# A change to a kernel

A Trainium2 kernel in raw Bass for eight cores. Each change is traced through the code before it is run; then its result is given, and at the end why.

## The inputs

From the reference program:

~~~python
kernel_name = 'mk_seq_postln_d2_jaxref_1024_30f440'
~~~

The reference program's inputs, by name, type and shape, before any split over the cores:

~~~text
L0_attn_x: float32 [8, 2048, 1024]
L0_attn_Wi: float32 [128, 1024]
L0_attn_bi: float32 [128]
L0_attn_Ws: float32 [128, 1024]
L0_attn_bs: float32 [128]
L0_attn_Wo: float32 [1024, 128]
L0_attn_bo: float32 [1024]
L0_attn_A: float32 [128, 128]
L0_attn_B: float32 [128, 128]
L0_attn_C: float32 [128, 128]
L0_ffn_gate_w: float32 [8, 1024]
L0_ffn_gate_b: float32 [8]
L0_ffn_w1: float32 [8, 1024, 4096]
L0_ffn_b1: float32 [8, 4096]
L0_ffn_w2: float32 [8, 4096, 1024]
L0_ffn_b2: float32 [8, 1024]
L1_attn_Wk: float32 [1024, 1024]
L1_attn_Wq: float32 [1024, 1024]
L1_attn_Wv: float32 [1024, 1024]
L1_attn_Wu: float32 [1024, 1024]
L1_attn_kln_w: float32 [64]
L1_attn_kln_b: float32 [64]
L1_attn_qln_w: float32 [64]
L1_attn_qln_b: float32 [64]
L1_ffn_W_r: float32 [1024, 1024]
L1_ffn_W_k: float32 [1024, 1024]
L1_ffn_W_v: float32 [1024, 1024]
L1_ffn_mu_r: float32 [1024]
L1_ffn_mu_k: float32 [1024]
~~~

## The kernel

This version passes the check below. Parts that the changes do not touch are left out, as marked.

~~~python
import numpy as np
import concourse.bass as bass
import concourse.mybir as mybir
from concourse.bass_utils import run_bass_kernel_spmd
F32 = mybir.dt.float32
BF16 = mybir.dt.bfloat16
I32 = mybir.dt.int32
U32 = mybir.dt.uint32
AF = mybir.ActivationFunctionType
ALU = mybir.AluOpType
AX = mybir.AxisListType
T = 2048
D = 1024
NE = 8
HEADS = 16
TS = 512
EPS = 1e-5
HALF = 1024
NHALF = 256
COPIED = [k % 2 == 0 and (k // 2) % 8 != 7 for k in range(NHALF)]
NCOPY = sum(COPIED)
KIND = [[K for K in range(2 * NHALF) if COPIED[K % NHALF] == c] for c in (False, True)]
TURN = {K: i for kind in KIND for i, K in enumerate(kind)}
YW = 2560
BLOB = {}
_o = 0
for _n, _w in (("bi", 1), ("bs", 1), ("b1", 256), ("b2", 64), ("ident", 128), ("iota", 8),
               ("pj", 8), ("gb", 8), ("mur", 8), ("muk", 8), ("qlw", 1), ("qlb", 1),
               ("klw", 1), ("klb", 1), ("gw", 64), ("eps", 1)):
    BLOB[_n] = (_o, _o + _w)
    _o += _w
NBLOB = _o
BBLOB = {"ident": 0, "tri": 128, "ones": 256, "maskA": 384, "maskB": 512, "blk": 640}
def build():
    nc = bass.Bass("TRN2", target_bir_lowering=False)
    def din(name, shape, dtype=F32):
        return nc.dram_tensor(name, list(shape), dtype, kind="ExternalInput").ap()
    def scratch(name, shape, dtype):
        return nc.dram_tensor(name, list(shape), dtype).ap()
# ... lines 40 to 51 left out
    out_d = nc.dram_tensor("out", [T, D], F32, kind="ExternalOutput").ap()
# ... lines 53 to 60 left out
    def place(name, shape, dtype, off):
        per = int(np.prod(shape[1:])) * mybir.dt.size(dtype)
        assert off % 32 == 0 and off + per <= 212832, (name, off, per)
        return nc.alloc_sbuf_tensor_at(name, list(shape), dtype, offset=base + off)[:]
    HT, YT, XE, RG, SM = 0, 65536, 147456, 163840, 188416
    blob = place("blob_s", [128, NBLOB], F32, SM + 16384)
    bblob = place("bblob_s", [128, 768], BF16, SM + 18816)
    def cst(name):
        a, b = BLOB[name]
        return blob[:, a:b]
    def bcst(name):
        return bblob[:, BBLOB[name]:BBLOB[name] + 128]
    identF, identB = cst("ident"), bcst("ident")
    tanh_bf = place("tanh_bf", [128, T], BF16, SM)
    u_bf = place("u_bf", [128, T], BF16, SM + 4096)
# ... lines 76 to 80 left out
    AT = place("AT_s", [128, 128], BF16, SM + 22400)
    BT = place("BT_s", [128, 128], BF16, SM + 22656)
# ... lines 83 to 101 left out
    GT = HT + 49152
    def gtile(name, i, shape):
        return place(name, [128] + shape, F32, GT + 256 * i)
# ... lines 105 to 141 left out
    AO = 163904
# ... lines 143 to 150 left out
    PT = [place("PT%d" % i, [128, 1024], BF16, 196672 + 2048 * i) for i in range(3)]
# ... lines 152 to 159 left out
    x3 = place("x3", [128, 16, D], F32, 32768)
    x3T = place("x3T", [128, 8, 2050], BF16, 98304)
    WkB = place("WkB", [128, 8, D], BF16, 131104)
    WvfB = place("WvfB", [128, 8, D], BF16, 147488)
    x3b = place("x3b", [128, D], BF16, 196672)
    dmx = place("dmx", [128, 8, TS], BF16, AO)
    xr = place("xr", [128, 8, TS], BF16, AO + 8192)
    xk = place("xk", [128, 8, TS], BF16, AO + 16384)
    ka = place("ka", [128, 8, TS], BF16, AO + 24576)
    rg = place("rg", [128, 4, D], BF16, 0)
    zo = [place("zo%d" % i, [128, D], F32, 8192 + 4096 * i) for i in range(2)]
    krl = [place("krl%d" % i, [128, TS], BF16, 196672 + 2048 + 1024 * i) for i in range(2)]
    ps_all = nc.psum_tensor("ps_all", [128, 4096], F32).__enter__()[:]
    ps_bf = ps_all.bitcast(BF16)
    def bank(i, n=1):
        return ps_all[:, i * TS:(i + n) * TS]
    def sem(name):
        return nc.alloc_semaphore(name=name)
    def ge(eng, s, n):
        if n > 0:
            eng.wait_ge(s, n)
    bar = sem("bar")
    def barrier(eng, n):
        eng.drain().then_inc(bar, 1)
        eng.wait_ge(bar, 5 * n)
    def regs_ap(t, ap, reg):
        x = t.lower_ap(ap)
        return mybir.PhysicalAccessPattern(ap=x.ap, offset=x.offset, dtype=x.dtype,
                                           memref=x.memref, memsetref=x.memsetref,
                                           shape_register=reg, bass_ap=x.bass_ap)
    def held(t, out, lhsT, rhs, start, stop, reg=None, shared=False):
        mov = t.lower_ap(rhs) if reg is None else regs_ap(t, rhs, reg)
        dst = t.lower_ap(out) if reg is None else regs_ap(t, out, reg)
        inst = mybir.InstMatmult(
            start_tensor_calc=start, stop_tensor_calc=stop, is_transpose=False,
            is_fmap_onezero=False, is_weight_onezero=False, tile_size=(128, 128),
            tile_position=(0, 0), ldweights=False,
            bass_skip_group_check=shared, name=nc.get_next_instruction_name(),
            engine=mybir.EngineType.PE, ins=[mov, t.lower_ap(lhsT)], outs=[dst])
        return t.add_instruction(inst)
    def set_extents(t, move_cls, n0, n1, one_r):
        slots = [one_r] * 16
        slots[4], slots[12] = n0, n1
        ids = [nc.lookup_reg("%s" % r.name).reg_id for r in slots]
        word = [178, 16] + [0] * 10 + [1, 2, 0, 0, 0, 1] + [0] * 14 + ids + [0] * 16
        uses = [mybir.RegisterAccess(regref=r.name, dtype=mybir.dt.int32) for r in slots]
        t.add_instruction(move_cls(
            name=nc.get_next_instruction_name(), engine=mybir.EngineType.PE,
            ins=[uses[0], uses[4], uses[12]], outs=[], isa_opcode=178, instr=word, verify=True,
            op_name="MoveShape", ant_isa_is_sequencer_only=True, shape_registers=[0, 1],
            dge=False, registers=uses))
    def free_address(eng, ins, value):
        head, last = ins.ins.outs[0].reg_ap_offset.rsplit("_", 1)
        for q in range(int(last) - 6, int(last) + 1):
            try:
                reg = nc.lookup_reg("%s_%d" % (head, q))
            except Exception:
                continue
            if reg.allocated:
                eng.free_register(type(value.val)("%s_%d" % (head, q), eng.engine))
# ... lines 220 to 242 left out
    def slot(K):
        return ring[COPIED[K % NHALF]][TURN[K] % 2]
    def wait_weights(t, K):
        t.wait_ge(wl[COPIED[K % NHALF]][TURN[K] % 2], 16 * (TURN[K] // 2 + 1))
    def wait_slot(eng, K):
        if TURN[K] >= 2:
            E, c = divmod(KIND[COPIED[K % NHALF]][TURN[K] - 2], 32)
            if c < 16:
                eng.wait_ge(hmm, 32 * E + 2 * c + 2)
            else:
                eng.wait_ge(ymm, 16 * E + c - 16 + 1)
    def first_two(P, copied):
        return [K for K in KIND[copied] if K // NHALF == P][:2]
    def cnt3(s, n):
        return (n - s + 2) // 3
    def tensor_program(t):
        def c_chunk(n):
            lo = n * TS
            cb = bank(6 + n % 2)
            t.matmul(cb, BT, u_bf[:, lo:lo + TS], start=True, stop=True)
            if n == 0:
                t.matmul(cb[:, 1:TS], AT, sp_bf[:, 0:TS - 1], start=False,
                         stop=True, skip_group_check=True).then_inc(mmc, 1)
            else:
                t.matmul(cb, AT, sp_bf[:, lo - 1:lo + TS - 1], start=False,
                         stop=True, skip_group_check=True).then_inc(mmc, 1)
        t.wait_ge(wsm, 96)
        for nt in range(4):
            lo = nt * TS
            t.wait_ge(xtl[nt], 16)
            ge(t, evu, nt - 1)
            for dk in range(8):
                mm = t.matmul(bank(nt % 2), WiB[:, dk, :], xTb[:, dk, lo:lo + TS],
                              start=(dk == 0), stop=(dk == 7))
            mm.then_inc(mmu, 1)
            ge(t, evs, nt - 1)
            ge(t, evb, nt - 1)
            for dk in range(8):
                mm = t.matmul(bank(2 + nt % 2), WsB[:, dk, :], xTb[:, dk, lo:lo + TS],
                              start=(dk == 0), stop=(dk == 7))
            mm.then_inc(mms, 1)
# ... lines 284 to 296 left out
        def scan_step(s):
            n = s // TS
            t.wait_ge(act, s)
            t.matmul(bank(6 + n % 2)[:, s % TS:s % TS + 1], AT, tanh_bf[:, s - 1:s],
                     start=False, stop=True, skip_group_check=True).then_inc(spe, 1)
        def route(P):
            t.wait_ge(stt, P + 1)
            for tt in range(8):
                n = 8 * P + tt
                lo = tt * 128
                ge(t, zev, n - 1)
                for j in range(2):
                    mm = t.matmul(bank(2 * (tt % 2) + j), state[P][:, lo:lo + 128],
                                  Mw[:, j * TS:(j + 1) * TS], start=True, stop=True)
                mm.then_inc(atm, 1)
            t.wait_ge(zev, 8 * P + 8)
            def gate_mm(tt):
                t.wait_ge(tev, 8 * P + tt + 1)
                for dk in range(8):
                    mm = t.matmul(bank(4)[:, tt * 8:tt * 8 + 8], x1T[tt % 2][:, dk, :],
                                  cst("gw")[:, dk * 8:dk * 8 + 8],
                                  start=(dk == 0), stop=(dk == 7))
                mm.then_inc(gmm, 1)
# ... lines 320 to 342 left out
        def experts(P):
            step = [HALF]
            def hook(w):
                if P == 0 and w % 4 == 3:
                    scan_step(step[0])
                    step[0] += 1
            def xe_tile(E, j):
                J = 8 * E + j
                t.wait_ge(xg[j % 4], 16 * (J // 4 + 1))
                ge(t, xel, J - 1)
                ps = ps_bf[:, (2 + j % 2) * D:(3 + j % 2) * D]
                for dk in range(8):
                    mm = t.transpose(ps[:, dk * 128:(dk + 1) * 128],
                                     xst[:, j % 4, dk * 128:(dk + 1) * 128], identB)
                mm.then_inc(xtp, 1)
            for j in range(8):
                xe_tile(8 * P, j)
            for e in range(8):
                E = 8 * P + e
# ... lines 362 to 387 left out
                for ob in range(8):
                    ge(t, yev, 2 * (8 * E + ob - 1))
                    y_ps = bank(4 if ob % 2 == 0 else 0, 2)
                    for hb in range(32):
# ... lines 392 to 403 left out
                        w += 1
                        if hb == 19 and e < 7:
                            xe_tile(E + 1, ob)
        def tail(P):
            for j in range(16):
                if j >= 2:
                    t.wait_ge(yca if j % 2 == 0 else ycv, 8 * P + j // 2)
                ps = bank(2 * (j % 2), 2)
                for ob in range(8):
                    mm = t.transpose(ps[:, ob * 128:(ob + 1) * 128],
                                     yT[:, ob, j * 128:(j + 1) * 128], identF)
                mm.then_inc(ttr, 1)
# ... lines 416 to 432 left out
    def scalar_program(a):
        off0, off1 = a.alloc_register("off0"), a.alloc_register("off1")
        a.wait_ge(cl, 32)
        for nt in range(4):
            lo = nt * TS
            a.wait_ge(evs, nt + 1)
            a.activation(sp_bf[:, lo:lo + TS], bank(2 + nt % 2), AF.Identity,
                         bias=cst("bs")).then_inc(evb, 1)
        a.wait_ge(mmM, 1)
        a.activation(Mw, bank(4, 2), AF.Copy).then_inc(evM, 1)
        a.wait_ge(mmc, 2)
        def scan_step(s):
            if s > 0:
                a.wait_ge(spe, s)
            a.activation(tanh_bf[:, s:s + 1], bank(6 + (s // TS) % 2)[:, s % TS:s % TS + 1],
                         AF.Tanh).then_inc(act, 1)
        for s in range(HALF):
            scan_step(s)
        def route(P):
            a.wait_ge(zag, 8 * (P + 1))
            a.activation(lnv, mv[:, :, 1], AF.Ln, bias=cst("eps")).then_inc(lvl, 1)
            a.wait_ge(lvl, P + 1)
            a.activation(rstd, lnv, AF.Exp, scale=-0.5).then_inc(lrs, 1)
# ... lines 456 to 465 left out
        def evict(n, tt):
            a.wait_ge(ttx, n + 1)
            ge(a, gmm, n - 1)
            a.activation(x1T[tt % 2].rearrange("p a b -> p (a b)"), bank(2 * (tt % 2), 2),
                         AF.Copy).then_inc(tev, 1)
        def experts(P):
            step = [HALF]
            def steps(k):
                if P == 0:
                    for _ in range(k):
                        scan_step(step[0])
                        step[0] += 1
            for e in range(8):
                E = 8 * P + e
# ... lines 480 to 486 left out
                for ob in range(8):
                    steps(8)
                    y_ps = bank(4 if ob % 2 == 0 else 0, 2)
                    b2 = cst("b2")[:, e * 8 + ob:e * 8 + ob + 1]
                    a.wait_ge(ymm, 16 * E + 2 * ob + 2)
                    ge(a, yev, 16 * E + 2 * ob)
                    cp = a.activation(yT[:, ob, bass.ds(s0, TS)], y_ps[:, 0:TS], AF.Identity,
                                      bias=b2)
                    cp.then_inc(yev, 1)
                    free_address(a, cp, s0)
                    a.wait_ge(yev, 16 * E + 2 * ob + 1)
                    cp = a.activation(yT[:, ob, bass.ds(s1, TS)], y_ps[:, TS:1024],
                                      AF.Identity, bias=b2)
                    cp.then_inc(yev, 1)
                    free_address(a, cp, s1)
                a.free_register(s0.val)
                a.free_register(s1.val)
        def tail(P):
            for j in range(0, 16, 2):
                J = 16 * P + j
                a.wait_ge(ttr, J + 1)
                ge(a, yst[J % 3], 16 * (J // 3))
                a.activation(ysb[J % 3], bank(0, 2), AF.Copy).then_inc(yca, 1)
        def comb(n):
            b = n % 2 if n >= 8 else 0
            a.wait_ge(cva, n + 1)
            a.activation(lnv[:, 0:1], mv[:, 0, 1:2], AF.Ln, bias=cst("eps")).then_inc(clg, 1)
            a.wait_ge(clg, n + 1)
            a.activation(rstd[:, 0:1], lnv[:, 0:1], AF.Exp, scale=-0.5).then_inc(crs, 1)
            a.wait_ge(cnm, n + 1)
            a.activation(cX1[b], cX1[b], AF.Identity, bias=nmr[:, 0:1],
                         scale=rstd[:, 0:1]).then_inc(cx2, 1)
# ... lines 519 to 535 left out
    def vector_program(v):
        v.memset(bank(4, 2), 0.0).then_inc(pz, 1)
        v.wait_ge(cl, 32)
        for nt in range(4):
            lo = nt * TS
            v.wait_ge(mmu, nt + 1)
            v.tensor_scalar_add(u_bf[:, lo:lo + TS], bank(nt % 2), cst("bi")).then_inc(evu, 1)
            v.wait_ge(mms, nt + 1)
            v.tensor_scalar_add(spf[nt // 2][:, lo % HALF:lo % HALF + TS], bank(2 + nt % 2),
                                cst("bs")).then_inc(evs, 1)
        v.wait_ge(evs, 4)
        def route(P):
# ... lines 548 to 551 left out
            for tt in range(8):
# ... lines 553 to 555 left out
                v.tensor_tensor(z8[:, tt, :], bank(2 * (tt % 2), 2), xt[tt % 2],
                                ALU.add).then_inc(zev, 1)
                v.wait_ge(zev, n + 1)
                v.bn_stats(bnst[:, tt, 0, :], z8[:, tt, 0:TS]).then_inc(zst, 1)
# ... lines 560 to 564 left out
            v.wait_ge(zag, 8 * (P + 1))
            v.scalar_tensor_tensor(nmr, mv[:, :, 0], -1.0, rstd, ALU.mult,
                                   ALU.mult).then_inc(lnm, 1)
            for tt in range(8):
                v.wait_ge(x1r, 8 * P + tt + 1)
                v.tensor_copy(out=x1b[:, tt, :], in_=z8[:, tt, :]).then_inc(x1c, 1)
            k = [28 * P]
            def nxt(ins):
                ins.then_inc(gch, 1)
                k[0] += 1
                v.wait_ge(gch, k[0])
            v.wait_ge(gmm, 8 * (P + 1))
            gb3 = cst("gb").rearrange("p (o e) -> p o e", o=1).to_broadcast([128, 8, 8])
            io3 = cst("iota").rearrange("p (o e) -> p o e", o=1).to_broadcast([128, 8, 8])
            lgp = bank(4)[:, 0:64].rearrange("p (t e) -> p t e", t=8)
            nxt(v.tensor_tensor(lg, lgp, gb3, ALU.add))
            nxt(v.reduce_max(grmx, lg, AX.X))
            nxt(v.tensor_tensor(lg, lg, grmx.to_broadcast([128, 8, 8]), ALU.subtract))
            v.wait_ge(gex, P + 1)
            nxt(v.reduce_sum(gsum, pp, AX.X))
            nxt(v.reciprocal(grec, gsum))
            nxt(v.tensor_tensor(pp, pp, grec.to_broadcast([128, 8, 8]), ALU.mult))
            for tt in range(8):
                v.max(top8[:, tt, :], pp[:, tt, :])
            nxt(v.drain())
            for tt in range(8):
                v.max_index(idx8[:, tt, :], top8[:, tt, :], pp[:, tt, :])
            v.tensor_copy(out=g12[:, P], in_=top8[:, :, 0:2])
            nxt(v.drain())
            nxt(v.tensor_copy(out=idf, in_=idx8[:, :, 0:2]))
            for q in range(2):
                v.tensor_tensor(oh[q], io3, idf[:, :, q:q + 1].to_broadcast([128, 8, 8]),
                                ALU.is_equal)
            nxt(v.drain())
            nxt(v.tensor_tensor(msk, oh[0], oh[1], ALU.add))
            nxt(v.memset(cum[:, 0, :], 0.0))
            v.tensor_copy(out=mskb, in_=msk.rearrange("p t e -> p (t e)"))
            for tt in range(8):
                v.wait_ge(gch, k[0])
                v.tensor_tensor(cum[:, tt + 1, :], cum[:, tt, :], msk[:, tt, :],
                                ALU.add).then_inc(ntr, 1)
                v.wait_ge(ntr, 9 * P + tt + 1)
            v.tensor_copy(out=cumb, in_=cum.rearrange("p t e -> p (t e)"))
            nxt(v.drain())
            v.wait_ge(rmm, P + 1)
            v.tensor_copy(out=rk, in_=bank(5)[:, 0:64].rearrange("p (t e) -> p t e", t=8))
            v.tensor_copy(out=ncnt, in_=bank(5)[:, 64:72])
            nxt(v.drain())
            nxt(v.tensor_tensor_scan(scum, ncnt, ncnt, 0.0, ALU.add, ALU.bypass))
            nxt(v.tensor_sub(sexc, scum, ncnt))
            nxt(v.tensor_scalar(tab2[:, 0, :], ncnt, 0.5, 0.25, ALU.mult, ALU.add))
            nxt(v.tensor_copy(out=half, in_=tab2[:, 0, :]))
            nxt(v.tensor_copy(out=tab2[:, 0, :], in_=half))
# ... lines 618 to 620 left out
            v.tensor_copy(out=tabf[:, 2, :], in_=sexc)
            nxt(v.drain())
            nxt(v.tensor_tensor(tab2[:, 1, :], sexc, tabf[:, 0, :], ALU.add))
            nxt(v.tensor_scalar_min(tabf[:, 3, :], tab2[:, 1, :], 2048.0))
            v.tensor_copy(out=ntab[:, P], in_=tabf)
            nxt(v.tensor_tensor(rkt, rk, sexc.rearrange("p (o e) -> p o e", o=1).to_broadcast(
                [128, 8, 8]), ALU.add))
            for q in range(2):
                v.wait_ge(gch, k[0])
                nxt(v.tensor_tensor(prod, oh[q], rkt, ALU.mult))
                v.reduce_sum(posf[:, q, :], prod, AX.X)
                v.drain()
            pj = cst("pj").rearrange("p (o j) -> p o j", o=1)
            for w in range(2):
                v.tensor_tensor(gixf[:, :, 4 * w:4 * w + 4],
                                pj[:, :, 0:4].to_broadcast([128, 8, 4]),
                                tabf[:, 2 + w, :].rearrange("p (e o) -> p e o", o=1).to_broadcast(
                                    [128, 8, 4]), ALU.add)
            nxt(v.drain())
            nxt(v.tensor_scalar_min(gixf, gixf, 2047.0))
            v.tensor_copy(out=gidx, in_=gixf)
            v.drain().then_inc(x1c, 1)
            v.wait_ge(x1c, 9 * (P + 1))
            v.tensor_copy(out=rpos[:, P], in_=posf.rearrange("p a b -> p (a b)"))
            v.drain().then_inc(gfin, 1)
            v.drain().then_inc(ntr, 1)
        def experts(P):
            def xe_tile(E, j):
                v.wait_ge(xtp, 8 * E + j + 1)
                v.tensor_copy(out=xeT[:, :, j * 128:(j + 1) * 128],
                              in_=ps_bf[:, (2 + j % 2) * D:(3 + j % 2) * D].rearrange(
                                  "p (c q) -> p c q", c=8)).then_inc(xel, 1)
            for j in range(8):
                xe_tile(8 * P, j)
            for e in range(8):
                E = 8 * P + e
                for hb in range(32):
                    v.wait_ge(hmm, 32 * E + hb + 1)
                    v.tensor_scalar(hT[:, hb, :], bank(2 if hb % 2 == 0 else 0, 2),
                                    cst("b1")[:, e * 32 + hb:e * 32 + hb + 1], 0.0,
                                    ALU.add, ALU.max).then_inc(hev, 1)
                if P == 1:
                    comb(e)
# ... lines 664 to 666 left out
        def tail(P):
            for j in range(1, 16, 2):
                J = 16 * P + j
                v.wait_ge(ttr, J + 1)
                ge(v, yst[J % 3], 16 * (J // 3))
                v.tensor_copy(out=ysb[J % 3], in_=bank(2, 2)).then_inc(ycv, 1)
        def comb(n):
# ... lines 674 to 677 left out
            v.wait_ge(gxl[b], 16 * (k + 1))
            v.scalar_tensor_tensor(cX1[b], cY1[b], g12[:, n // 8, i, 0:1], cX1[b], ALU.mult,
                                   ALU.add).then_inc(cz, 1)
            v.wait_ge(cz, 2 * n + 1)
            v.scalar_tensor_tensor(cX1[b], cY2[b], g12[:, n // 8, i, 1:2], cX1[b], ALU.mult,
                                   ALU.add).then_inc(cz, 1)
            v.wait_ge(cz, 2 * n + 2)
            v.bn_stats(bnst[:, 0, 0, :], cX1[b][:, 0:TS]).then_inc(cst_, 1)
# ... lines 686 to 690 left out
            v.wait_ge(cva, n + 1)
            v.scalar_tensor_tensor(nmr[:, 0:1], mv[:, 0, 0:1], -1.0, rstd[:, 0:1], ALU.mult,
                                   ALU.mult).then_inc(cnm, 1)
            v.wait_ge(cx2, n + 1)
            if n >= 8:
# ... lines 696 to 716 left out
    def sync_program(s):
# ... lines 718 to 720 left out
        def load_copy(K):
            wait_slot(s, K)
            i = TURN[K] % NCOPY
            if K < NHALF:
                s.wait_ge(cw[i % 4], 16 * (i // 4 + 1))
            s.dma_start(out=slot(K), in_=wb_d[i]).then_inc(wl[1][TURN[K] % 2], 16)
# ... lines 727 to 739 left out
        def experts(P):
            for e in range(8):
                E = 8 * P + e
                for c in range(32):
                    if c == 8 and P == 1:
                        if e > 0:
                            comb_store(e - 1)
                        comb_load(e)
                    K = 32 * E + c
                    if COPIED[K % NHALF] and K not in first_two(P, True):
                        load_copy(K)
            if P == 1:
                comb_store(7)
        def tail(P):
            for j in range(16):
                J = 16 * P + j
                s.wait_ge(yca if j % 2 == 0 else ycv, 8 * P + j // 2 + 1)
                s.dma_start(out=ys_d[P][j * 128:(j + 1) * 128, :],
                            in_=ysb[J % 3]).then_inc(yst[J % 3], 16)
            for i in range(3):
                s.wait_ge(yst[i], 16 * cnt3(i, 16 * (P + 1)))
        def comb_load(n):
            b = n % 2 if n >= 8 else 0
            k = n if n < 8 else (n - 8) // 2 + (8 if b == 0 else 0)
            ge(s, x2s[b], 16 * k)
            s.dma_start(out=cX1[b], in_=x1_d[n * 128:(n + 1) * 128, :]).then_inc(gxl[b], 16)
        def comb_store(n):
            b = n % 2 if n >= 8 else 0
            s.wait_ge(cx2, n + 1)
            s.wait_ge(cxb, n + 1)
            s.dma_start(out=x2_d[n * 128:(n + 1) * 128, :], in_=cX1[b]).then_inc(x2s[b], 16)
            s.dma_start(out=x2b_d[n * 128:(n + 1) * 128, :], in_=cXb[b]).then_inc(x2bs[b], 16)
# ... lines 772 to 800 left out
    def gpsimd_program(g):
        for dst, src in ((WiB, wi_d), (WsB, ws_d), (AT, at_d), (BT, bt_d), (Cb, c_d),
                         (WoB, wo_d)):
            if dst is WiB or dst is WsB:
                dst = dst.rearrange("p a b -> p (a b)")
            g.dma_start(out=dst, in_=src).then_inc(wsm, 16)
        for nt in range(4):
            g.dma_start(out=xTb[:, :, nt * TS:(nt + 1) * TS],
                        in_=xT_d[:, nt * TS:(nt + 1) * TS].rearrange(
                            "(c p) t -> p c t", p=128)).then_inc(xtl[nt], 16)
        def cast(i):
            if i >= 4:
                g.wait_ge(cw[i % 4], 16 * (i // 4))
            g.dma_start(out=wb_d[i], in_=w_d[KIND[True][i]]).then_inc(cw[i % 4], 16)
        def load_cast(K):
            wait_slot(g, K)
            g.dma_start(out=slot(K), in_=w_d[K % NHALF]).then_inc(wl[0][TURN[K] % 2], 16)
        def route(P):
            g.wait_ge(bol, 16 * (P + 1))
            for tt in range(8):
                n = 8 * P + tt
                g.wait_ge(xld[tt % 2], 16 * (n // 2 + 1))
                g.tensor_tensor(out=xt[tt % 2], in0=xt[tt % 2], in1=bo_bc,
                                op=ALU.add).then_inc(xbo, 1)
            g.wait_ge(gfin, P + 1)
            for tt in range(8):
# ... lines 827 to 833 left out
        def gather(n):
            b = n % 2 if n >= 8 else 0
            ge(g, cz, 2 * n - (2 if n > 8 else 0))
            for q, dst in ((0, cY1[b]), (1, cY2[b])):
                g.indirect_dma_start(
                    out=dst, out_offset=None, in_=ys_d[n // 8][:, :],
                    in_offset=bass.IndirectOffsetOnAxis(
                        ap=rpos[:, n // 8, q * 8 + n % 8:q * 8 + n % 8 + 1],
                        axis=0)).then_inc(gyl[b], 16)
        def rows(E, j):
            P, e = E // 8, E % 8
            J = 8 * E + j
            ge(g, xtp, J - 3)
            g.indirect_dma_start(
                out=xst[:, j % 4, :], out_offset=None, in_=xs_d[P][:, :],
                in_offset=bass.IndirectOffsetOnAxis(ap=gidx[:, e, j:j + 1],
                                                    axis=0)).then_inc(xg[j % 4], 16)
        def experts(P):
            for j in range(8):
                rows(8 * P, j)
            for e in range(8):
                E = 8 * P + e
                for c in range(32):
                    K = 32 * E + c
                    if not COPIED[K % NHALF] and K not in first_two(P, False):
                        load_cast(K)
                    if c == 3 and e < 7:
                        for j in range(4):
                            rows(E + 1, j)
                    if c == 7 and P == 1:
                        gather(e)
                    if c in (23, 25, 27, 29) and e < 7:
                        rows(E + 1, (c - 15) // 2)
        for K in first_two(0, False):
# ... lines 868 to 900 left out
    x3r = sem("x3_ready"); x3t = sem("x3_transposed"); x3ea = sem("x3T_act"); x3ed = sem("x3T_dve")
    dmr = sem("diff_ready"); xrr = sem("xr_ready"); xkr = sem("xk_ready")
    frm = sem("r_mm"); fre = sem("r_ready"); fkm = sem("k_mm"); fkr = sem("k_relu")
    fke = sem("k_ready"); fvm = sem("fv_mm"); fz = sem("z4_gated"); fz2 = sem("z4_made")
    f4s = sem("z4_stats"); f4a = sem("z4_aggr"); f4l = sem("l4_log"); f4r = sem("l4_rstd")
    f4n = sem("l4_nmr"); fo = sem("out_ready"); fst = [sem("fst0"), sem("fst1")]
    AIDX = [(qt, c) for qt in range(16) for c in range(qt // 4 + 1)]
    UNITS = []
# ... lines 909 to 911 left out
    XC = []
    for u_ in UNITS:
        XC.append((XC[-1] if XC else 0) + (2 if u_[2] else 1))
    NX = XC[-1]
    J_END = [max(i for i, u in enumerate(UNITS) if u[0] == j_) for j_ in range(4)]
    def xcount(U):
        return NX * (U // 20) + XC[U % 20]
    def first_slot(m):
        return range(2 * (m - 12), 2 * (m - 11)) if 12 <= m < 32 else range(0)
    def a_bank(h, i):
        return (6 if h % 8 == 0 else 0) + i % 2
    def a_slot(i):
        return range(40 * i // 16, 40 * (i + 1) // 16) if i < 16 else range(0)
    def layer1_tensor(t):
# ... lines 926 to 938 left out
        def var_mm(m):
            t.wait_ge(sqd, m + 1)
            ge(t, rsd, m - 1)
            t.matmul(bank(4 + m % 2), bcst("blk"), sqb[m % 2], start=True,
                     stop=True).then_inc(vvm, 1)
# ... lines 944 to 978 left out
        def a_rows(h):
            t.wait_ge(mcr, h + 1)
            t.transpose(bank(0)[0:16, 0:128], mcol, identF).then_inc(mtr, 1)
        def s_unit(h, i):
            U = 20 * h + i
# ... lines 984 to 1000 left out
        def pv_unit(h, i):
            U = 20 * h + i
# ... lines 1003 to 1018 left out
                t.wait_ge(nrd, 32)
                t.wait_ge(xpd, 8 * NX)
                t.wait_ge(mlr, 8)
            project(hf)
            a_rows(8 * hf)
            for h in range(8 * hf, 8 * hf + 8):
                more = h % 8 != 7
                for i in range(20):
                    s_unit(h, i)
                    if more:
                        for x in a_slot(i):
                            a_chunk(h + 1, x)
                        if i == 17:
                            a_rows(h + 1)
                    if i > 0:
                        pv_unit(h, i - 1)
                pv_unit(h, 19)
        t.wait_ge(wul, 16)
        t.wait_ge(nrd, 64)
        t.wait_ge(xpd, 16 * NX)
        def x3_transpose(tt):
            t.wait_ge(x3r, tt + 1)
            if tt >= 2:
                t.wait_ge(x3ea if tt % 2 == 0 else x3ed, tt // 2)
            ps = bank(4 + 2 * (tt % 2), 2)
            for c in range(8):
                mm = t.transpose(ps[:, c * 128:(c + 1) * 128], x3[:, tt, c * 128:(c + 1) * 128],
                                 identF)
            mm.then_inc(x3t, 1)
        for tt in range(16):
            ge(t, zwd, tt - 1)
            for j in range(2):
                for g in range(8):
                    mm = t.matmul(bank(2 * (tt % 2) + j), aoT[:, g, tt * 128:(tt + 1) * 128],
                                  WuB[:, g, j * TS:(j + 1) * TS],
                                  start=(g == 0), stop=(g == 7))
            mm.then_inc(wum, 1)
            if tt >= 2:
                x3_transpose(tt - 2)
        x3_transpose(14)
        x3_transpose(15)
        t.wait_ge(x3ea, 8)
        t.wait_ge(x3ed, 8)
        t.wait_ge(wrl, 16)
        t.wait_ge(wkl, 16)
        t.wait_ge(wvfl, 16)
        for b in range(4):
            t.wait_ge(xrr, b + 1)
            for i in range(4):
                n = 4 * b + i
                if i < 2:
                    ge(t, fz, 4 * b + i - 1 if b > 0 else 0)
                    ge(t, fz, 4 * b)
                t.wait_ge(zwd, 16)
                ge(t, fre, n - 1)
                for j in range(2):
                    for c in range(8):
                        mm = t.matmul(bank(2 * (i % 2) + j), xr[:, c, i * 128:(i + 1) * 128],
                                      WrB[:, c, j * TS:(j + 1) * TS],
                                      start=(c == 0), stop=(c == 7))
                mm.then_inc(frm, 1)
            t.wait_ge(xkr, b + 1)
            for cp in range(8):
                ge(t, fke, 8 * b + cp - 1)
                for c in range(8):
                    mm = t.matmul(bank(4 + cp % 2), WkB[:, c, cp * 128:(cp + 1) * 128],
                                  xk[:, c, :], start=(c == 0), stop=(c == 7))
                mm.then_inc(fkm, 1)
            t.wait_ge(fke, 8 * (b + 1))
            t.wait_ge(fre, 4 * (b + 1))
            for i in range(4):
                n = 4 * b + i
                ge(t, fz, n - 1)
                for j in range(2):
                    for c in range(8):
                        mm = t.matmul(bank(2 * (i % 2) + j), ka[:, c, i * 128:(i + 1) * 128],
                                      WvfB[:, c, j * TS:(j + 1) * TS],
                                      start=(c == 0), stop=(c == 7))
                mm.then_inc(fvm, 1)
    def layer1_scalar(a):
        for tt in range(0, 16, 2):
            a.wait_ge(vmm, tt + 1)
            a.activation(Vg[:, tt, :, 0:64], bank(0, 2).rearrange("p (h s) -> p h s", s=64),
                         AF.Copy).then_inc(vea, 1)
        def rstd_of(m):
            a.wait_ge(vvm, m + 1)
            a.activation(bank(4 + m % 2), bank(4 + m % 2), AF.Ln,
                         bias=cst("eps")).then_inc(lnd, 1)
            a.wait_ge(lnd, m + 1)
            ge(a, qnr, m - 1)
            a.activation(rsb[m % 2], bank(4 + m % 2), AF.Exp, scale=-0.5).then_inc(rsd, 1)
        def project(hf):
            for m in range(32 * hf, 32 * hf + 32):
                a.wait_ge(pmm, m + 1)
                ge(a, vvm, m - 1)
                a.activation(sqb[m % 2], bank(m % 4), AF.Square).then_inc(sqd, 1)
                if m > 32 * hf:
                    rstd_of(m - 1)
            rstd_of(32 * hf + 31)
        def recip(h, j):
            jj = 4 * h + j
            a.wait_ge(pvd, 20 * h + J_END[j] + 1)
            ge(a, nrd, jj)
            a.activation(rl[0:64, :], bank(6 + jj % 2)[64:128, :], AF.Ln).then_inc(rcl, 1)
            a.wait_ge(rcl, jj + 1)
            a.activation(rl[0:64, :], rl[0:64, :], AF.Exp, scale=-1.0).then_inc(rcd, 1)
        for hf in range(2):
            project(hf)
            for h in range(8 * hf, 8 * hf + 8):
                for i, (j, k0, diag) in enumerate(UNITS):
                    U = 20 * h + i
                    if i == 2 and h % 8 != 0:
                        recip(h - 1, 3)
                    if i - 3 in J_END:
                        recip(h, J_END.index(i - 3))
                    sb = 2 + 2 * (U % 2)
                    a.wait_ge(smm, U + 1)
                    ge(a, pvd, U - 2)
                    if diag:
                        for x in range(2):
                            c0 = (k0 + x - 4 * j) * 128
                            a.activation(PT[U % 3][:, x * TS + c0:(x + 1) * TS],
                                         bank(sb + x)[:, c0:TS], AF.Exp).then_inc(xpd, 1)
                    else:
                        a.activation(PT[U % 3], bank(sb, 2), AF.Exp).then_inc(xpd, 1)
            recip(8 * hf + 7, 3)
        def apply3(tt):
            i = tt % 8
            a.wait_ge(z3a, tt + 1)
            ge(a, l3n, tt - 7)
            a.activation(lnv[:, i:i + 1], mv[:, i, 1:2], AF.Ln, bias=cst("eps")).then_inc(l3l, 1)
            a.wait_ge(l3l, tt + 1)
            a.activation(rstd[:, i:i + 1], lnv[:, i:i + 1], AF.Exp, scale=-0.5).then_inc(l3r, 1)
            a.wait_ge(l3n, tt + 1)
            a.activation(x3[:, tt, :], x3[:, tt, :], AF.Identity, bias=nmr[:, i:i + 1],
                         scale=rstd[:, i:i + 1]).then_inc(x3r, 1)
        def evict3(tt):
            a.wait_ge(x3t, tt + 1)
            a.activation(x3T[:, :, 1 + tt * 128:1 + (tt + 1) * 128],
                         bank(4 + 2 * (tt % 2), 2).rearrange("p (c q) -> p c q", c=8),
                         AF.Copy).then_inc(x3ea, 1)
        for tt in range(16):
            apply3(tt)
            if tt >= 2 and tt % 2 == 0:
                evict3(tt - 2)
        evict3(14)
        def apply4(n):
            i = n % 2
            a.wait_ge(f4a, n + 1)
            a.activation(lnv[:, i:i + 1], mv[:, i, 1:2], AF.Ln, bias=cst("eps")).then_inc(f4l, 1)
            a.wait_ge(f4l, n + 1)
            a.activation(rstd[:, i:i + 1], lnv[:, i:i + 1], AF.Exp, scale=-0.5).then_inc(f4r, 1)
            a.wait_ge(f4n, n + 1)
            a.activation(zo[i], zo[i], AF.Identity, bias=nmr[:, i:i + 1],
                         scale=rstd[:, i:i + 1]).then_inc(fo, 1)
        for b in range(4):
            for i in range(4):
                n = 4 * b + i
                a.wait_ge(frm, n + 1)
                ge(a, fz, n - 3)
                a.activation(rg[:, i, :], bank(2 * (i % 2), 2), AF.Sigmoid).then_inc(fre, 1)
            for cp in range(8):
                a.wait_ge(fkm, 8 * b + cp + 1)
                ge(a, fke, 8 * b + cp - 1)
                a.activation(krl[cp % 2], bank(4 + cp % 2), AF.Relu).then_inc(fkr, 1)
            for i in range(4):
                apply4(4 * b + i)
    def layer1_vector(v):
        v.tensor_scalar_mul(cst("qlw"), cst("qlw"), 0.125).then_inc(qsc, 1)
        v.tensor_scalar_mul(cst("qlb"), cst("qlb"), 0.125).then_inc(qsc, 1)
        v.memset(mch, -3.0e38).then_inc(mcs, 1)
        v.wait_ge(mcs, 1)
        v.wait_ge(qsc, 2)
        for tt in range(1, 16, 2):
            v.wait_ge(vmm, tt + 1)
            v.tensor_copy(out=Vg[:, tt, :, 0:64],
                          in_=bank(2, 2).rearrange("p (h s) -> p h s", s=64)).then_inc(ved, 1)
        def centre(sl):
            p = sl % 2
            w3 = wst[p].rearrange("p a (h s) -> p (a h) s", s=64)
            v.wait_ge(wsl[p], 16 * (sl // 2 + 1))
            ge(v, wcm, sl)
            v.reduce_sum(wsum.rearrange("p (a o) -> p a o", o=1), w3, AX.X).then_inc(wcs, 1)
            v.wait_ge(wcs, sl + 1)
            ge(v, wcd, sl - 1)
            v.tensor_scalar_mul(wmean[sl % 2], wsum, -1.0 / 64).then_inc(wcm, 1)
        def scale(m):
            which = (m // 4) % 2
            v.wait_ge(rsd, m + 1)
            ge(v, qkr, 2 * m - 2)
            v.scalar_tensor_tensor(qtmp[m % 2], bank(m % 4),
                                   cst("qlw" if which == 0 else "klw"), rsb[m % 2],
                                   ALU.mult, ALU.mult).then_inc(qnr, 1)
        def shift(m):
            sl, nt = m // 4, m % 4
            gi, which = (sl // 2) % 4, sl % 2
            dst = (Qh, Kh)[which][gi]
            bb = cst("qlb" if which == 0 else "klb")
            v.wait_ge(qnr, m + 1)
            for x in range(2):
                lo = 64 * x
                v.tensor_scalar_add(dst[x][0:64, nt * TS:(nt + 1) * TS],
                                    qtmp[m % 2][lo:lo + 64, :],
                                    bb[lo:lo + 64, :]).then_inc(qkr, 1)
        def project(hf):
            m0 = 32 * hf
            centre(8 * hf)
            centre(8 * hf + 1)
            for m in range(m0, m0 + 34):
                sl, nt = m // 4, m % 4
                if m < m0 + 32 and nt == 0 and sl % 8 != 0 and sl % 8 != 7:
                    centre(sl + 1)
                for i in first_slot(m - m0):
                    a_max(8 * hf, i)
                if m0 < m <= m0 + 32:
                    scale(m - 1)
                if m >= m0 + 2:
                    shift(m - 2)
        def a_max(h, i):
            qt, c = AIDX[i]
            a = 40 * h + i
            w = (qt % 4 + 1) * 128 if c == qt // 4 else TS
            v.wait_ge(amm, a + 1)
            v.reduce_max(mch[:, qt, c:c + 1], bank(a_bank(h, i))[:, 0:w], AX.X).then_inc(mxd, 1)
        def a_rowmax(h):
            v.wait_ge(mxd, 40 * (h + 1))
            ge(v, mtr, h)
            v.reduce_max(mcol, mch, AX.X).then_inc(mcr, 1)
        def a_rows(h):
            v.wait_ge(mtr, h + 1)
            ge(v, mdl, 32 * h)
            v.tensor_scalar_mul(mhi, bank(0)[0:16, 0:128], -1.0).then_inc(mhr, 1)
            v.wait_ge(mhr, h + 1)
            v.scalar_tensor_tensor(mlo, bank(0)[0:16, 0:128], -1.0, mhi, ALU.mult,
                                   ALU.subtract).then_inc(mlr, 1)
        def normalise(h, j):
            jj = 4 * h + j
            g, hl = h // 2, h % 2
            acc = bank(6 + jj % 2)
            v.wait_ge(pvd, 20 * h + J_END[j] + 1)
            v.wait_ge(rcd, jj + 1)
            v.tensor_tensor(aoT[hl * 64:(hl + 1) * 64, g, j * TS:(j + 1) * TS], acc[0:64, :],
                            rl[0:64, :], ALU.mult).then_inc(nrd, 1)
        for hf in range(2):
            project(hf)
            a_rowmax(8 * hf)
            a_rows(8 * hf)
            for h in range(8 * hf, 8 * hf + 8):
                more = h % 8 != 7
                for i in range(20):
                    if more:
                        for x in a_slot(i):
                            a_max(h + 1, x)
                        if i == 16:
                            a_rowmax(h + 1)
                        if i == 17:
                            a_rows(h + 1)
                    if i == 3 and h % 8 != 0:
                        normalise(h - 1, 3)
                    if i - 4 in J_END:
                        normalise(h, J_END.index(i - 4))
            normalise(8 * hf + 7, 3)
        v.wait_ge(smm, 320)
        v.memset(x3T[:, :, 0:1], 0.0).then_inc(mcs, 1)
        def evict3(tt):
            v.wait_ge(x3t, tt + 1)
            v.tensor_copy(out=x3T[:, :, 1 + tt * 128:1 + (tt + 1) * 128],
                          in_=bank(4 + 2 * (tt % 2), 2).rearrange("p (c q) -> p c q",
                                                                  c=8)).then_inc(x3ed, 1)
        for tt in range(16):
            i = tt % 8
            v.wait_ge(wum, tt + 1)
            v.wait_ge(x2r[tt // 4], 64)
            v.tensor_tensor(x3[:, tt, :], bank(2 * (tt % 2), 2), x3[:, tt, :],
                            ALU.add).then_inc(zwd, 1)
            v.wait_ge(zwd, tt + 1)
            v.bn_stats(bnst[:, i, 0, :], x3[:, tt, 0:TS]).then_inc(z3s, 1)
            v.bn_stats(bnst[:, i, 1, :], x3[:, tt, TS:D]).then_inc(z3s, 1)
            v.wait_ge(z3s, 2 * tt + 2)
            v.bn_aggr(mv[:, i, :], bnst[:, i, :, :]).then_inc(z3a, 1)
            v.wait_ge(z3a, tt + 1)
            v.wait_ge(l3r, tt + 1)
            ge(v, x3r, tt - 7)
            v.scalar_tensor_tensor(nmr[:, i:i + 1], mv[:, i, 0:1], -1.0, rstd[:, i:i + 1],
                                   ALU.mult, ALU.mult).then_inc(l3n, 1)
            if tt >= 3 and tt % 2 == 1:
                evict3(tt - 2)
        evict3(15)
        v.wait_ge(x3ed, 8)
        v.wait_ge(x3ea, 8)
        v.wait_ge(mcs, 2)
        for b in range(4):
            lo = b * TS
            v.wait_ge(dmr, b + 1)
            ge(v, frm, 4 * b)
            for c in range(8):
                op = v.scalar_tensor_tensor(xr[:, c, :], dmx[:, c, :], cst("mur")[:, c:c + 1],
                                            x3T[:, c, lo:lo + TS], ALU.mult, ALU.add)
            v.drain().then_inc(xrr, 1)
            ge(v, fkm, 8 * b)
            for c in range(8):
                op = v.scalar_tensor_tensor(xk[:, c, :], dmx[:, c, :], cst("muk")[:, c:c + 1],
                                            x3T[:, c, lo:lo + TS], ALU.mult, ALU.add)
            v.drain().then_inc(xkr, 1)
            ge(v, fvm, 4 * b)
            for cp in range(8):
                v.wait_ge(fkr, 8 * b + cp + 1)
                v.tensor_tensor(ka[:, cp, :], krl[cp % 2], bank(4 + cp % 2),
                                ALU.mult).then_inc(fke, 1)
            for i in range(4):
                n = 4 * b + i
                k = n % 2
                v.wait_ge(fvm, n + 1)
                v.wait_ge(fre, n + 1)
                ge(v, fst[k], 16 * (n // 2))
                v.tensor_tensor(zo[k], bank(2 * (i % 2), 2), rg[:, i, :],
                                ALU.mult).then_inc(fz, 1)
                v.wait_ge(fz, n + 1)
                v.tensor_tensor(zo[k], zo[k], x3[:, n, :], ALU.add).then_inc(fz2, 1)
                v.wait_ge(fz2, n + 1)
                v.bn_stats(bnst[:, k, 0, :], zo[k][:, 0:TS]).then_inc(f4s, 1)
                v.bn_stats(bnst[:, k, 1, :], zo[k][:, TS:D]).then_inc(f4s, 1)
                v.wait_ge(f4s, 2 * n + 2)
                ge(v, fo, n - 1)
                v.bn_aggr(mv[:, k, :], bnst[:, k, :, :]).then_inc(f4a, 1)
                v.wait_ge(f4a, n + 1)
                v.wait_ge(f4r, n + 1)
                v.scalar_tensor_tensor(nmr[:, k:k + 1], mv[:, k, 0:1], -1.0, rstd[:, k:k + 1],
                                       ALU.mult, ALU.mult).then_inc(f4n, 1)
    def layer1_sync(s):
        for i in range(4):
            s.dma_start_transpose(out=xT2[:, :, i * TS:(i + 1) * TS],
                                  in_=x2b_d[i * TS:(i + 1) * TS, :]).then_inc(x2l[i], 16)
        for sl in range(16):
            ge(s, wcd, sl - 1)
            if sl == 8:
                s.wait_ge(pmm, 32)
            s.dma_start(out=wst[sl % 2].rearrange("p a b -> p (a b)"),
                        in_=wqk_d[sl]).then_inc(wsl[sl % 2], 16)
            if sl in (9, 15):
                for h in range(8 * (sl // 15), 8 * (sl // 15) + 8):
                    gi, hl = (h // 2) % 4, h % 2
                    s.wait_ge(mlr, h + 1)
                    s.wait_ge(one, 17 if h < 8 else 25)
                    s.dma_start(out=Qh[gi][hl][64:65, :], in_=mhi).then_inc(mdl, 16)
                    s.dma_start(out=Qh[gi][hl][65:66, :], in_=mlo).then_inc(mdl, 16)
        s.wait_ge(pvd, 320)
        for tt in range(16):
            s.dma_start(out=x3[:, tt, :],
                        in_=x2_d[tt * 128:(tt + 1) * 128, :]).then_inc(x2r[tt // 4], 16)
        for n in range(16):
            s.wait_ge(fo, n + 1)
            s.dma_start(out=out_d[n * 128:(n + 1) * 128, :], in_=zo[n % 2]).then_inc(fst[n % 2], 16)
        s.wait_ge(fst[0], 128)
        s.wait_ge(fst[1], 128)
    def layer1_gpsimd(g):
        g.dma_start(out=WvB.rearrange("p a b -> p (a b)"), in_=wv_d).then_inc(wvl, 16)
        def centre(sl):
            p = sl % 2
            g.wait_ge(wcm, sl + 1)
            ge(g, pmm, 4 * (sl - 1))
            g.tensor_tensor(
                out=wqkb[p].rearrange("p a (h s) -> p (a h) s", s=64),
                in0=wst[p].rearrange("p a (h s) -> p (a h) s", s=64),
                in1=wmean[p].rearrange("p (a o) -> p a o", o=1).to_broadcast([128, 16, 64]),
                op=ALU.add).then_inc(wcd, 1)
        for i in range(4):
            for h in range(2):
# ... lines 1387 to 1408 left out
        for b in range(4):
            lo = b * TS
            ge(g, xkr, b)
            g.tensor_tensor(out=dmx, in0=x3T[:, :, 1 + lo:1 + lo + TS],
                            in1=x3T[:, :, lo:lo + TS], op=ALU.subtract).then_inc(dmr, 1)
    with nc.Block() as block:
        @block.tensor
        def _(t):
            tensor_program(t)
        @block.scalar
        def _(a):
            scalar_program(a)
        @block.vector
        def _(v):
            vector_program(v)
        @block.sync
        def _(s):
            sync_program(s)
        @block.gpsimd
        def _(g):
            gpsimd_program(g)
    return nc
def _prep_shared(i):
# ... lines 1432 to 1434 left out
    C = np.ascontiguousarray
    def A(k):
        return np.asarray(i[k], f32)
    def rows(w):
        return C(w.reshape(8, 128, -1).transpose(1, 0, 2).reshape(128, -1))
# ... lines 1440 to 1453 left out
    parts = {
# ... lines 1455 to 1460 left out
        "gb": one * A("L0_ffn_gate_b")[None, :],
        "mur": A("L1_ffn_mu_r").reshape(8, 128).T, "muk": A("L1_ffn_mu_k").reshape(8, 128).T,
        "qlw": np.tile(A("L1_attn_qln_w").reshape(64, 1), (2, 1)),
        "qlb": np.tile(A("L1_attn_qln_b").reshape(64, 1), (2, 1)),
        "klw": np.tile(A("L1_attn_kln_w").reshape(64, 1), (2, 1)),
        "klb": np.tile(A("L1_attn_kln_b").reshape(64, 1), (2, 1)),
# ... lines 1467 to 1503 left out
~~~

## The check

Each version is built for the chip and then run in the instruction-level simulator with its race detector on. The run must end, and the outputs must be finite and agree with the reference within bounds. A version can fail by a data race, a semaphore race, a deadlock, NaN or inf, wrong values, a read of memory that it has not written, or a refusal by the build. The simulator fills memory that was never written with NaN and refuses most reads of bytes that still belong to an earlier tile.

## Change 1, to the kernel above

~~~diff
--- before.py
+++ after.py
@@ -1066,9 +1066,6 @@
             t.wait_ge(xrr, b + 1)
             for i in range(4):
                 n = 4 * b + i
-                if i < 2:
-                    ge(t, fz, 4 * b + i - 1 if b > 0 else 0)
-                    ge(t, fz, 4 * b)
                 t.wait_ge(zwd, 16)
                 ge(t, fre, n - 1)
                 for j in range(2):
@@ -1080,18 +1077,19 @@
             t.wait_ge(xkr, b + 1)
             for cp in range(8):
                 ge(t, fke, 8 * b + cp - 1)
+                if cp == 0:
+                    ge(t, fz, 4 * b)
                 for c in range(8):
                     mm = t.matmul(bank(4 + cp % 2), WkB[:, c, cp * 128:(cp + 1) * 128],
                                   xk[:, c, :], start=(c == 0), stop=(c == 7))
                 mm.then_inc(fkm, 1)
             t.wait_ge(fke, 8 * (b + 1))
-            t.wait_ge(fre, 4 * (b + 1))
             for i in range(4):
                 n = 4 * b + i
                 ge(t, fz, n - 1)
                 for j in range(2):
                     for c in range(8):
-                        mm = t.matmul(bank(2 * (i % 2) + j), ka[:, c, i * 128:(i + 1) * 128],
+                        mm = t.matmul(bank(6 - 2 * (i % 2) + j), ka[:, c, i * 128:(i + 1) * 128],
                                       WvfB[:, c, j * TS:(j + 1) * TS],
                                       start=(c == 0), stop=(c == 7))
                 mm.then_inc(fvm, 1)
@@ -1171,18 +1169,24 @@
             a.wait_ge(f4n, n + 1)
             a.activation(zo[i], zo[i], AF.Identity, bias=nmr[:, i:i + 1],
                          scale=rstd[:, i:i + 1]).then_inc(fo, 1)
+        def gate(b, i):
+            n = 4 * b + i
+            a.wait_ge(frm, n + 1)
+            ge(a, fz, n - 3)
+            a.activation(rg[:, i, :], bank(2 * (i % 2), 2), AF.Sigmoid).then_inc(fre, 1)
+        for i in range(4):
+            gate(0, i)
         for b in range(4):
-            for i in range(4):
-                n = 4 * b + i
-                a.wait_ge(frm, n + 1)
-                ge(a, fz, n - 3)
-                a.activation(rg[:, i, :], bank(2 * (i % 2), 2), AF.Sigmoid).then_inc(fre, 1)
             for cp in range(8):
                 a.wait_ge(fkm, 8 * b + cp + 1)
                 ge(a, fke, 8 * b + cp - 1)
                 a.activation(krl[cp % 2], bank(4 + cp % 2), AF.Relu).then_inc(fkr, 1)
-            for i in range(4):
+            for i in (0, 2):
                 apply4(4 * b + i)
+                apply4(4 * b + i + 1)
+                if b < 3:
+                    gate(b + 1, i)
+                    gate(b + 1, i + 1)
     def layer1_vector(v):
         v.tensor_scalar_mul(cst("qlw"), cst("qlw"), 0.125).then_inc(qsc, 1)
         v.tensor_scalar_mul(cst("qlb"), cst("qlb"), 0.125).then_inc(qsc, 1)
@@ -1307,31 +1311,33 @@
         v.wait_ge(x3ed, 8)
         v.wait_ge(x3ea, 8)
         v.wait_ge(mcs, 2)
-        for b in range(4):
+        def mix(b, dst, mu, used, done):
             lo = b * TS
             v.wait_ge(dmr, b + 1)
-            ge(v, frm, 4 * b)
+            ge(v, used, b * (4 if dst is xr else 8))
             for c in range(8):
-                op = v.scalar_tensor_tensor(xr[:, c, :], dmx[:, c, :], cst("mur")[:, c:c + 1],
-                                            x3T[:, c, lo:lo + TS], ALU.mult, ALU.add)
-            v.drain().then_inc(xrr, 1)
-            ge(v, fkm, 8 * b)
-            for c in range(8):
-                op = v.scalar_tensor_tensor(xk[:, c, :], dmx[:, c, :], cst("muk")[:, c:c + 1],
-                                            x3T[:, c, lo:lo + TS], ALU.mult, ALU.add)
-            v.drain().then_inc(xkr, 1)
+                v.scalar_tensor_tensor(dst[:, c, :], dmx[:, c, :], cst(mu)[:, c:c + 1],
+                                       x3T[:, c, lo:lo + TS], ALU.mult, ALU.add)
+            v.drain().then_inc(done, 1)
+        mix(0, xr, "mur", frm, xrr)
+        mix(0, xk, "muk", fkm, xkr)
+        for b in range(4):
             ge(v, fvm, 4 * b)
             for cp in range(8):
                 v.wait_ge(fkr, 8 * b + cp + 1)
                 v.tensor_tensor(ka[:, cp, :], krl[cp % 2], bank(4 + cp % 2),
                                 ALU.mult).then_inc(fke, 1)
+            if b < 3:
+                mix(b + 1, xr, "mur", frm, xrr)
             for i in range(4):
                 n = 4 * b + i
                 k = n % 2
                 v.wait_ge(fvm, n + 1)
                 v.wait_ge(fre, n + 1)
+                if i == 2 and b < 3:
+                    mix(b + 1, xk, "muk", fkm, xkr)
                 ge(v, fst[k], 16 * (n // 2))
-                v.tensor_tensor(zo[k], bank(2 * (i % 2), 2), rg[:, i, :],
+                v.tensor_tensor(zo[k], bank(6 - 2 * (i % 2), 2), rg[:, i, :],
                                 ALU.mult).then_inc(fz, 1)
                 v.wait_ge(fz, n + 1)
                 v.tensor_tensor(zo[k], zo[k], x3[:, n, :], ALU.add).then_inc(fz2, 1)
~~~

### Trace

1. The diff, hunk by hunk.
 - Tensor, R: two `fz` waits are removed; banks 0-3 stay.
 - Tensor, K and V: `ge(t, fz, 4 * b)` is added at cp == 0 (banks 4, 5). `t.wait_ge(fre, 4 * (b + 1))` is removed. V output moves from banks 0-3 to `bank(6 - 2 * (i % 2) + j)`.
 - Scalar: the Sigmoid becomes `gate`. Block 0 is gated up front, block b+1 in pairs between the `apply4` pairs of block b.
 - Vector: `mix` replaces the inline xr and xk code. Block b+1's xr is built after ka of block b, and its xk at i == 2. The z read moves to `bank(6 - 2 * (i % 2), 2)`.

2. Bank maps. V with i even writes banks 6 and 7, with i odd banks 4 and 5. The vector reads `bank(6, 2)` or `bank(4, 2)` for the same parity, so writer and reader agree. Each matmul is [128, 512] fp32, one bank. Bank 7 ends at column 4096, the end of `ps_all`.

3. Do R's banks 0-3 still need the removed `fz` waits? Only R writes them now and only `gate` reads them. For b = 0, `t.wait_ge(zwd, 16)` covers the Wu results. For n = 2 the bank pair was read by gate n = 0, and `ge(t, fre, n - 1)` asks for 1. For n = 4 the previous user is n = 2, and fre >= 3 covers it. For n = 15 the previous user is 13, and fre >= 14 covers it. Every pair is closed by `fre`.

4. K's banks 4 and 5 are now shared with V at i = 1 and 3. For b = 1, cp = 0, the last reader is z of n = 3, which raises fz to 4; `ge(t, fz, 4 * b)` asks for 4. cp = 1 follows on the same queue, so bank 5 has the same cover. For b = 3 the value is 12, reached by z(11). Within a block, fke >= 8b+cp-1 means that the multiply of cp-2 finished, and that multiply had waited for its Relu through `fkr`. For b = 0, x3ea and x3ed at 8 have freed banks 4-7.

5. V's accesses. At i = 0, fz >= 4b-1 covers z(4b-2), the last read of banks 6 and 7. At i = 1, the last users of banks 4 and 5 in the block are the Relu and multiply of cp = 6 and 7; `t.wait_ge(fke, 8 * (b + 1))` covers both. At i = 2, fz >= 4b+1 says z(4b) has read banks 6 and 7. At i = 3, fz >= 4b+2 says the same of z(4b+1) and banks 4 and 5. `fz` is raised by the very instruction that reads the bank. The Trainium skill's PSUM page says that two engines on one bank and quadrant collide even at different addresses. Here each bank passes from engine to engine by an engine-attached increment. The removed `fre` wait protected banks 0-3 from V, which no longer touches them.

6. Can an early gate overwrite an rg slice still in use? `rg[:, i, :]` of block b is read by z(4b+i), which raises fz to 4b+i+1. gate(b+1, i) has n = 4b+4+i and asks `ge(a, fz, n - 3)`, that is 4b+i+1. For gate(1, 0) it is 1, for gate(3, 3) it is 12. The second vector operation reads zo and x3, not rg. z(n) waits for fre n+1, and gates are still issued in the order of n, so that count names the right gate.

7. xr and xk reuse. mix(b+1, xr) waits for frm 4(b+1): all four R groups of block b. TensorE completes matmuls in program order, as the TensorE page states, so the last group stands for all. mix(b+1, xk) waits for fkm 8(b+1), all K groups of block b. The factors 4 and 8 come from `dst is xr`; the calls pass xr with frm and xk with fkm. Both copies end in `v.drain().then_inc(done, 1)`, so all eight slices have landed before xrr or xkr rises.

8. dmx has one buffer. gpsimd writes block b+1 after `ge(g, xkr, b)` with its index b+1, thus xkr >= b+1. That is raised by the drain after mix(b, xk), and mix(b, xr) was drained earlier on the same queue. mix(b+1, xr) waits for dmr b+2. The gpsimd write of block b+2 waits until xkr = b+2, after mix(b+1, xk). No mix sees the wrong dmx, though the two reads are now farther apart.

9. ka and krl. The vector has `ge(v, fvm, 4 * b)` before rewriting ka. For krl, `ge(a, fke, 8 * b + cp - 1)` at b = 1, cp = 0 asks for 7, which is the multiply that used krl[0] at cp = 6. These are unaffected.

10. Statistics buffers. z(n) waits for the store of n-2 through fst; bn_aggr waits for fo >= n-1, apply4(n-2). apply4 still runs in the order 0, 1, 2, 3 of each block, because (i, i+1) is issued for i in (0, 2). mv, lnv, rstd and nmr keep two columns with the same waits. The inserted mix touches none of them.

11. Deadlock, middle trip b = 1. The vector finishes ka (fke 16), then mix(2, xr): frm 8 was met before K(1). dmr 3 needs xkr 2, raised in block 0 at i == 2. Tensor V(4) needs fz 3, V(5) needs fz 4, V(6) fz 5, V(7) fz 6. z(4) needs fvm 5 and fre 5; gate(1, 0) lies earlier on the scalar queue. Scalar runs apply4(4) and apply4(5), then gate(2, 0), which needs frm 9.

12. Is frm 9 reachable while scalar waits there? Tensor must finish V(7), needing fz 6, which z(5) gives and apply4(5) already implied. R(8) needs xrr 3, done in mix(2, xr), and fre 7 from gate(1, 2), done. R(9) needs fre 8, done. Gates 8 and 9 pass. R(10) and R(11) need fre 9 and 10, which these two supply.

13. Meanwhile the vector at i == 2 waits for fvm 7, fre 7, dmr 3 and fkm 16, all reachable. z(6) waits for fst[0] = 48, the store of n = 4 after fo 5. Its rstd wait is met by apply4(6), which comes after gate(2, 1); that gate needs only frm 10. K(2) then needs xkr 3 and fz 8, both without any later scalar work than gate(2, 1) and apply4(6) and (7). The cycle does not close.

14. Ends. In block 0, the four gates need frm 1..4, R(2) and R(3) need fre 1 and 2, and mix(0, ...) needs only dmr 1. K(0) waits for xkr 1, and the cp = 0 `fz` wait has value 0. In block 3 no mix and no gate is issued; z(14) and z(15) need fre 15 and 16, given by gate(3, 2) and gate(3, 3) in block 2's scalar trip. The totals stay xrr 4, xkr 4, fre 16, so no count drifts. Each of these semaphores is raised by one engine in order.

15. Legality. No tile, dtype or address is new. z has one PSUM input and rg in SBUF. `mix` and `gate` are defined before use. The omitted parts of layer1_gpsimd only precede the printed dmx loop.

16. The riskiest new access is K(b+1) writing banks 4 and 5 after V's odd tiles; `ge(t, fz, 4 * b)` closes it. Next is the early gate over rg, closed by `ge(a, fz, n - 3)`. No fault was found in the traced orders, so the forecast is a pass.

Verdict before the run: it passes the check (chance of passing: 93 in 100).

### Result

The version passed the check. It also gave the right result on a Trainium2 chip.

## Why change 1 passed

A near version deadlocked:

~~~text
DeadlockException: Deadlock detected!
simulate(): machine quiescent with 5 timeline(s) still parked — deadlock:
  Core 0: DVE waits for ACT, ACT waits for PE, PE waits for DVE.
  Core 0: DVE is stuck at I-43417 (EventSemaphore, just before kernel.py:1350): l4_rstd (Sem251) is 0 and must be >= 1. ACT I-38815 (Activation, kernel.py:1168) would add 1, but comes 6 instructions after I-38809, where ACT is stuck; 15 more instructions would add to it.
[cut]
~~~

From that version to this one (the hunks that bear on the fault; 3 others are left out):

~~~diff
--- before.py
+++ after.py
@@ -1170,18 +1170,22 @@
             a.activation(zo[i], zo[i], AF.Identity, bias=nmr[:, i:i + 1],
                          scale=rstd[:, i:i + 1]).then_inc(fo, 1)
+        def gate(b, i):
+            n = 4 * b + i
+            a.wait_ge(frm, n + 1)
+            ge(a, fz, n - 3)
+            a.activation(rg[:, i, :], bank(2 * (i % 2), 2), AF.Sigmoid).then_inc(fre, 1)
+        for i in range(4):
+            gate(0, i)
         for b in range(4):
-            for i in range(4):
-                n = 4 * b + i
-                a.wait_ge(frm, n + 1)
-                ge(a, fz, n - 3)
-                a.activation(rg[:, i, :], bank(2 * (i % 2), 2), AF.Sigmoid).then_inc(fre, 1)
-                if b > 0:
-                    apply4(n - 4)
             for cp in range(8):
                 a.wait_ge(fkm, 8 * b + cp + 1)
                 ge(a, fke, 8 * b + cp - 1)
                 a.activation(krl[cp % 2], bank(4 + cp % 2), AF.Relu).then_inc(fkr, 1)
-        for i in range(4):
-            apply4(12 + i)
+            for i in (0, 2):
+                apply4(4 * b + i)
+                apply4(4 * b + i + 1)
+                if b < 3:
+                    gate(b + 1, i)
+                    gate(b + 1, i + 1)
     def layer1_vector(v):
         v.tensor_scalar_mul(cst("qlw"), cst("qlw"), 0.125).then_inc(qsc, 1)
~~~

The place most easily broken is the scalar queue around `gate(b + 1, i)`. In the passing kernel `apply4(0)` and `apply4(1)` come before `gate(1, 0)`. The gate needs frm 5, from R(4). On the tensor queue R(4) comes after V(3), whose `ge(t, fz, n - 1)` asks for fz 2. z(1) gives that, after the vector has passed `v.wait_ge(f4r, n + 1)` for n = 0, and `apply4(0)` raises f4r to 1. The scalar work needed lies ahead of the gate.

The near version issued the Sigmoid of n = 4 first and `apply4(n - 4)` after it. The message shows DVE at l4_rstd 0, needing 1, from an Activation 6 instructions after the one where ACT is stuck. Counted back from the Exp through the f4l wait, Ln, f4a wait, Sigmoid and fz wait, that is the wait for frm 5. The message agrees: it says that ACT waits for PE, and it is the tensor queue that raises frm, while the fz wait would be on DVE. As printed, the message says of PE only that it waits for DVE. With the tensor queue of the passing kernel, PE is likely at V(3), since z(0) had already given fz 1. The rule comes from the code: each queue takes its waits in order, so a wait ahead of the work that releases it closes a cycle.

The trace in hindsight. Steps 11 to 13 decided it: they ran the scalar queue in order for b = 1 and found that R(8) and frm 9 are reachable because `apply4(4)` and `apply4(5)` precede `gate(2, 0)`. V(7) needs fz 6, z(5) gives it, and the recounts agree: fre 7 for R(8), fst[0] 48 for z(6), fkm 16 and dmr 3 for mix(2, xk).

The pass settles the doubts on deadlock, the rg slices and banks 4 to 7 in the simulator; the chip run gave the right result. Step 13 leaves out that `gate(2, 1)` also asks for fz 6, which `apply4(5)` already implies. Step 15 leaves the omitted part of layer1_gpsimd unread; dmr needs it to run to its end, but the change does not touch it. Step 16 names K(b+1) in banks 4 and 5 as the riskiest access, but the near version failed on the order that steps 11 to 13 had already closed.

To carry over. When a change issues the next block's work early on one engine's queue, follow each new wait through the other engines' queue order and check that none of them needs work placed later on the first queue.
